# A change to a kernel

A Trainium2 kernel in raw Bass for eight cores. Each change is traced through the code before it is run; then its result is given, and at the end why.

## The inputs

From the reference program:

~~~python
kernel_name = 'mk_prb_d1_jaxref_1024_72dfa4'
~~~

The reference program's inputs, by name, type and shape, before any split over the cores:

~~~text
L0_attn_x: float32 [4, 4096, 1024]
L0_attn_qkv_w: float32 [1024, 3072]
L0_attn_qkv_b: float32 [3072]
L0_attn_rq_w: float32 [1024, 256]
L0_attn_rq_b: float32 [256]
L0_attn_rkv_w: float32 [1024, 512]
L0_attn_rkv_b: float32 [512]
L0_attn_rout_w: float32 [256, 1024]
L0_attn_rout_b: float32 [1024]
L0_attn_out_w: float32 [1024, 1024]
L0_attn_out_b: float32 [1024]
L0_attn_gl_w: float32 [64, 1]
L0_attn_gr_w: float32 [64, 1]
L0_ffn_w_gate: float32 [4096, 1024]
L0_ffn_w_up: float32 [4096, 1024]
L0_ffn_w_down: float32 [1024, 4096]
~~~

## The kernel

This version passes the check below. Parts that the changes do not touch are left out, as marked.

~~~python
import numpy as np
import ml_dtypes
from contextlib import ExitStack
import concourse.bass as bass
import concourse.mybir as mybir
from concourse.bass_utils import run_bass_kernel_spmd
from concourse.alu_op_type import AluOpType as Alu
F32 = mybir.dt.float32
BF16 = mybir.dt.bfloat16
F16 = mybir.dt.float16
I16 = mybir.dt.int16
FP8 = mybir.dt.float8e4
AFT = mybir.ActivationFunctionType
AX = mybir.AxisListType
D = 1024
S = 4096
B = 4
NH = 16
HD = 64
WIN = 128
LD = 256
LH = 4
NLAT = 64
INNER = 4096
T = 2048
NT = 16
NEG = -1.0e9
C_H = 12609024.0
H_OFF = 1536.0
EPS = 1e-5
ARENA0 = 23552
ARENA_CAP = 229376
NXB = 9
def build_nc():
    nc = bass.Bass("TRN2", target_bir_lowering=False)
    def din(name, shape, dt=F32):
        return nc.dram_tensor(name, list(shape), dt, kind="ExternalInput").ap()
# ... lines 38 to 45 left out
    wg_l = din("wg_l", [16, 128, 2048])
    wu_l = din("wu_l", [16, 128, 2048])
    wd_l = din("wd_l", [16, 128, 2048])
# ... lines 49 to 61 left out
    y = nc.dram_tensor("y", [T, D], F32, kind="ExternalOutput").ap()
    xq_scr = nc.dram_tensor("xq_scr", [NT, 128, D], BF16, kind="Internal").ap()
    attn_scr = nc.dram_tensor("attn_scr", [NT, 128, D], F32, kind="Internal").ap()
    def nbytes(shape, dt):
        size = 1 if dt == FP8 else 2 if dt in (BF16, F16) else 4
        return int(np.prod(shape[1:])) * size
    def AT(name, shape, dt, off):
        assert off % 32 == 0, (name, off)
        assert off + nbytes(shape, dt) <= ARENA_CAP - ARENA0, name
        t = nc.alloc_sbuf_tensor_at(name, list(shape), dt, offset=ARENA0 + off)
        return t.ap()
    cursor = [0]
    def NEXT(name, shape, dt):
        off = cursor[0]
        cursor[0] = (off + nbytes(shape, dt) + 31) // 32 * 32
        return AT(name, shape, dt, off)
    identb = NEXT("identb", [128, 128], BF16)
    identh = NEXT("identh", [128, 128], F16)
    sxr = NEXT("sxr", [128, NT], F32)
    gsc = NEXT("gsc", [128, NT], F32)
    usc = NEXT("usc", [128, NT], F32)
    wsc = NEXT("wsc", [128, 8], F32)
    absS = NEXT("absS", [128, 96], F32)
    stt = NEXT("stt", [128, 4], F32)
    wrow = NEXT("wrow", [128, 4], F32)
    onesf = NEXT("onesf", [128, 130], F32)
    am = NEXT("am", [128, 1], F32)
    t1 = NEXT("t1", [128, 1], F32)
    t3 = NEXT("t3", [128, 1], F32)
# ... lines 91 to 93 left out
    F0 = cursor[0]
# ... lines 95 to 102 left out
    glgr = NEXT("glgr", [128, 2, HD], F32)
    bvg = NEXT("bvg", [128, NH], F32)
    rbg = NEXT("rbg", [128, NH], F32)
    XN = NEXT("XN", [128, 17, 8, 128], BF16)
    Wqkv = NEXT("Wqkv", [128, 8, 3 * D], BF16)
    Wrq = NEXT("Wrq", [128, 8, LD], BF16)
    Wvg = NEXT("Wvg", [128, 8, NH], BF16)
    Wout = NEXT("Wout", [128, 8, D], BF16)
    RVO = NEXT("RVO", [128, 2, D], BF16)
# ... lines 112 to 118 left out
    P = NEXT("P", [128, 2, 4, 256], BF16)
    PT = NEXT("PT", [128, 2, 8, 128], BF16)
# ... lines 121 to 123 left out
    slabA = NEXT("slabA", [128, 4, 1024], F32)
# ... lines 125 to 163 left out
    pooledT = AT("pooledT", [128, 8, 64], BF16, CX0 + 6144)
    rvz = AT("rvz", [128, 2, 2, 64], BF16, CX0 + 8192)
    poolz = AT("poolz", [128, 196], BF16, CX0 + 8192 + 512)
    WG = AT("WG", [128, 8, INNER], FP8, F0)
    WU = AT("WU", [128, 8, INNER], FP8, F0 + 32768)
    WD = AT("WD", [128, 32, D], FP8, F0 + 65536)
    H = AT("H", [128, 3, INNER], F32, F0 + 98304)
    XQ = AT("XQ", [128, 4, 8, 128], BF16, F0 + 147456)
    slab = AT("slab", [128, 4, 2048], F32, F0 + 155648)
    xh = AT("xh", [128, 2, 32, 128], BF16, F0 + 155648)
    atl = AT("atl", [128, 2, D], F32, F0 + 172032)
    yb = AT("yb", [128, 2, D], F32, F0 + 180224)
    sg_sb = AT("sg_sb", [128, 2, 512], F32, F0 + 188416)
    outb = AT("outb", [128, D], F32, F0 + 192512)
    psum = nc.alloc_psum_tensor("psum", [128, 4096], F32).ap()
    pb = [psum[:, 512 * i:512 * i + 512] for i in range(8)]
    pd = psum[:, 2048:3072]
    es = ExitStack()
    def sem(name):
        return es.enter_context(nc.semaphore(name))
    def sem2(name):
        return [sem(name + "0"), sem(name + "1")]
# ... lines 186 to 189 left out
    def stage_start(e, n):
        e.wait_ge(pe_done, n)
        e.wait_ge(act_done, n)
        e.wait_ge(dve_done, n)
        e.wait_ge(pool_done, n)
    def stage_end(e, own):
        e.drain().then_inc(own, 1)
# ... lines 197 to 218 left out
    GROUPS = [list(range(0, 5))] + [list(range(a, a + 4))
                                    for a in range(5, 33, 4)]
    NG = len(GROUPS)
    def x_src(j):
        if j == 0:
            return x_halo[:, :]
        if j <= NT:
            return x_own[128 * (j - 1):128 * j, :]
        return x_other[128 * (j - 17):128 * (j - 16), :]
    def is_own(j):
        return 1 <= j <= NT
    def sp_ln(e):
# ... lines 231 to 233 left out
        for j in range(33):
# ... lines 235 to 246 left out
            if j == 8:
# ... lines 248 to 254 left out
                ]:
                    e.dma_start(out=dst, in_=src).then_inc(const_in, 16)
    def dve_ln(e):
        n = 0
        e.memset(onesf[:, 0:1], 1.0)
        e.memset(onesf[0:1, 1:130], 1.0)
        e.memset(wsc[:, :], 0.0).then_inc(ones_ready, 1)
        for g, js in enumerate(GROUPS):
            m = len(js)
# ... lines 264 to 345 left out
        def x_copy(j):
            e.wait_ge(xt_mm, j + 1)
            e.copy(XN[:, j, :, :].rearrange("p a n -> p (a n)"),
                   pb[j % 4].bitcast(BF16)).then_inc(x_evac, 1)
        def xq_copy(i):
            e.wait_ge(xqt_mm, i + 1)
            if i >= 4:
                e.wait_ge(xq_out[i % 4], 16 * (i // 4))
            e.activation(out=xqt[:, i % 4, :], in_=pb[6 + i % 2].bitcast(F16),
                         func=AFT.Copy, bias=-H_OFF).then_inc(xq_evac, 1)
# ... lines 356 to 467 left out
    ab_in = [sem("ab_in%d" % i) for i in range(4)]
    abs_done = sem("abs_done")
    abs_sum = sem("abs_sum")
    abs_tot = sem("abs_tot")
    abs_row = sem("abs_row")
    xr_in = sem2("xr_in")
    pl_evac = sem("pl_evac")
    pl_tr = sem("pl_tr")
# ... lines 476 to 487 left out
    rq_mm = sem("rq_mm")
    rq_evac = sem("rq_evac")
# ... lines 490 to 516 left out
    def s_view(p):
        return psum[:, 1024 * p:1024 * p + 1024].rearrange(
            "p (b h j) -> p h b j", b=2, h=4)
    def sp_attn(e):
        for t in range(NT):
            if t >= 2:
                e.wait_ge(o_evac, 2 * (t - 1))
            e.dma_start(out=xres[:, t % 2, :],
                        in_=x_own[128 * t:128 * t + 128, :]
                        ).then_inc(xr_in[t % 2], 16)
            for idx in range(6 * t, 6 * t + 6):
                mat, sl = divmod(idx, 32)
                src = (wg_l, wu_l, wd_l)[mat]
                if idx >= 4:
                    e.wait_ge(abs_done, idx - 3)
                e.dma_start(out=slabA[:, idx % 4, :],
                            in_=src[sl // 2, :, 1024 * (sl % 2):
                                    1024 * (sl % 2) + 1024]
                            ).then_inc(ab_in[idx % 4], 16)
    def pe_attn(e):
        def qk_chunk(bank, col, half, j):
            for oc in range(4):
                c0 = col + 512 * half + 128 * oc
                for kk in range(8):
                    inst = e.matmul(bank[:, 128 * oc:128 * oc + 128],
                                    Wqkv[:, kk, c0:c0 + 128], XN[:, j, kk, :],
                                    start=(kk == 0), stop=(kk == 7))
            return inst
        def v_chunk(bank, half, j):
            c0 = 2048 + 512 * half
            for kk in range(8):
                inst = e.matmul(bank[:, :], XN[:, j, kk, :],
                                Wqkv[:, kk, c0:c0 + 512],
                                start=(kk == 0), stop=(kk == 7))
            return inst
        def vgate_chunk(bank, j):
            for kk in range(8):
                inst = e.matmul(bank[:, 256:272], XN[:, j, kk, :],
                                Wvg[:, kk, :], start=(kk == 0),
                                stop=(kk == 7))
            return inst
        def rq_chunk(bank, j):
            for oc in range(2):
                for kk in range(8):
                    inst = e.matmul(bank[:, 128 * oc:128 * oc + 128],
                                    Wrq[:, kk, 128 * oc:128 * oc + 128],
                                    XN[:, j, kk, :], start=(kk == 0),
                                    stop=(kk == 7))
            return inst
# ... lines 566 to 585 left out
        def p_turn(t, g):
            bank = pb[4].bitcast(BF16)
            for i in range(4):
                for kc in range(2):
                    o = 128 * (2 * i + kc)
                    inst = e.transpose(bank[:, o:o + 128],
                                       P[:, g % 2, i, 128 * kc:128 * kc + 128],
                                       identb[:, :])
            inst.then_inc(t_mm, 1)
        def values(t, g):
            for i in range(4):
                h = 8 * (g // 2) + 2 * i + g % 2
                for kc in range(2):
                    inst = e.matmul(pb[5][:, 66 * i:66 * i + 66],
                                    PT[:, g % 2, 2 * i + kc, :],
                                    vext[:, (t + 1 - kc) % 3, h, :],
                                    start=(kc == 0), stop=(kc == 1))
            inst.then_inc(a_mm, 1)
        def remote(half):
            for pair in range(2):
                inst = e.matmul(pb[6 + half][:, :], lpT[:, pair, :],
                                RVO[:, pair, 512 * half:512 * half + 512],
                                start=(pair == 0), stop=(pair == 1))
            inst.then_inc(r_mm, 1)
# ... lines 610 to 613 left out
        bank = pb[4].bitcast(BF16)
# ... lines 615 to 655 left out
        for t in range(NT + 1):
# ... lines 657 to 774 left out
            if now:
# ... lines 776 to 779 left out
                if nxt:
                    rq_chunk(pb[7], t + 2)
                    vgate_chunk(pb[7], t + 2)
                for pair in range(2):
                    inst = e.matmul(pb[7][:, 272:288], lpT[:, pair, :],
                                    RVOg[:, pair, :], start=(pair == 0),
                                    stop=(pair == 1))
                inst.then_inc(rq_mm, 1)
        e.wait_ge(abs_sum, 1)
        e.matmul(pb[4][0:1, 0:3], onesf[:, 0:1], stt[:, 0:3],
                 start=True, stop=True).then_inc(abs_tot, 1)
        e.wait_ge(abs_row, 1)
        e.matmul(pb[5][:, 0:3], onesf[0:1, 1:129], wrow[0:1, 0:3],
                 start=True, stop=True).then_inc(abs_tot, 1)
    def dve_attn(e):
        def k_copy(bank, half, j):
            e.wait_ge(k_mm, 2 * j + half + 1)
            e.tensor_tensor(
                out=k_fm[:, j % 3, 4 * half:4 * half + 4, :],
                in0=bank.rearrange("p (a n) -> p a n", a=4),
                in1=qkb[:, 8 + 4 * half:12 + 4 * half].unsqueeze(
                    2).broadcast_to([128, 4, 128]),
                op=Alu.add).then_inc(k_evac, 1)
        def q_copy(bank, half, t):
            e.wait_ge(q_mm, 2 * t + half + 1)
            e.scalar_tensor_tensor(
                out=q_fm[:, t % 2, 4 * half:4 * half + 4, :],
                in0=bank.rearrange("p (a n) -> p a n", a=4), scalar=0.125,
                in1=qkb[:, 4 * half:4 * half + 4].unsqueeze(
                    2).broadcast_to([128, 4, 128]),
                op0=Alu.mult, op1=Alu.add).then_inc(q_evac, 1)
        def v_copy(bank, half, j):
            e.wait_ge(v_mm, 2 * j + half + 1)
            sl = slice(512 * half, 512 * half + 512)
            e.tensor_tensor(
                out=vext[:, j % 3, 8 * half:8 * half + 8, 0:64],
                in0=bank.rearrange("p (h d) -> p h d", h=8),
                in1=vb[:, sl].rearrange("p (h d) -> p h d", h=8),
                op=Alu.add).then_inc(v_evac, 1)
        def rq_copy(bank, n, j, q, g):
            e.wait_ge(rq_mm, n + 1)
            last = None
            if j is not None:
                last = e.tensor_tensor(out=vext[:, j % 3, :, 65],
                                       in0=bank[:, 256:272], in1=bvg[:, :],
                                       op=Alu.add)
            if g:
                last = e.tensor_tensor(out=rgl[:, :], in0=bank[:, 272:288],
                                       in1=rbg[:, :], op=Alu.add)
            if q:
                last = e.scalar_tensor_tensor(
                    out=rq_fm[:, :, :],
                    in0=bank[:, 0:256].rearrange("p (a n) -> p a n", a=2),
                    scalar=0.125, in1=rqb[:, :].unsqueeze(2).broadcast_to(
                        [128, 2, 128]), op0=Alu.mult, op1=Alu.add)
            last.then_inc(rq_evac, 1)
        def row_max(t, g):
            e.wait_ge(s_mm, 2 * t + g // 2 + 1)
            e.tensor_reduce(out=smax[:, g % 2, :], in_=s_view(g % 2),
                            axis=AX.XY, op=Alu.max,
                            negate=True).then_inc(mx_done, 1)
        def pt_copy(t, g):
            e.wait_ge(t_mm, 4 * t + g + 1)
            if 4 * t + g >= 2:
                e.wait_ge(a_mm, 4 * t + g - 1)
            e.tensor_copy(PT[:, g % 2, :, :].rearrange("p a n -> p (a n)"),
                          pb[4].bitcast(BF16)).then_inc(pt_evac, 1)
# ... lines 847 to 887 left out
        for pair in range(2):
# ... lines 889 to 896 left out
            e.tensor_reduce(
                out=zt[:, :],
                in_=obuf[:, 0, :].rearrange("p (h d) -> p h d", h=NH),
                axis=AX.X, op=Alu.add).then_inc(rvo_step, 1)
            e.wait_ge(rvo_step, 3 * pair + 2)
            e.tensor_copy(RVOg[:, pair, :], zt[:, :]).then_inc(rvo_step, 1)
        def o_copy(half, k):
            e.wait_ge(o_mm, 2 * k + half + 1)
            sl = slice(512 * half, 512 * half + 512)
            e.tensor_tensor(out=obuf[:, k % 2, sl], in0=pb[7 - half][:, :],
                            in1=xres[:, k % 2, sl],
                            op=Alu.add).then_inc(o_evac, 1)
        def r_copy(half, t):
            e.wait_ge(r_mm, 2 * t + half + 1)
            sl = slice(512 * half, 512 * half + 512)
            e.tensor_tensor(out=rem[:, sl], in0=pb[6 + half][:, :],
                            in1=routb[:, sl], op=Alu.add).then_inc(r_evac, 1)
        gs = 0
        for t in range(NT + 1):
            now = t < NT
            nxt = t + 1 < NT
            prev = t >= 1
            if prev:
                e.wait_ge(a_evac, 4 * t)
                e.reciprocal(out=rs[:, :],
                             in_=AVs[:, :, 64]).then_inc(gstep, 1)
# ... lines 923 to 938 left out
            if prev:
# ... lines 940 to 943 left out
                e.wait_ge(gstep, gs)
                e.reciprocal(out=zt[:, :], in_=et[:, :]).then_inc(gstep, 1)
                gs += 1
                e.wait_ge(gstep, gs)
# ... lines 948 to 952 left out
            if now:
                e.wait_ge(ls_mm, t + 1)
                lsc = pb[6][:, 0:256].rearrange("p (h l) -> p h l", h=4)
                e.tensor_reduce(out=lm[:, :], in_=lsc, axis=AX.X,
                                op=Alu.max).then_inc(lmx_done, 1)
                e.wait_ge(lmx_done, t + 1)
                e.tensor_tensor(out=lsf[:, :, :], in0=lsc,
# ... lines 960 to 963 left out
            if nxt:
                k_copy(pb[7], 0, t + 2)
            if prev:
                e.wait_ge(gstep, gs)
                if t >= 2:
                    e.wait_ge(mt_mm, 2 * (t - 1))
                e.tensor_tensor(
# ... lines 971 to 985 left out
            if now:
# ... lines 987 to 1008 left out
                if prev:
                    e.wait_ge(rq_mm, t + 2)
                e.tensor_copy(lpT[:, :, :].rearrange("p a n -> p (a n)"),
                              pb[4].bitcast(BF16)[:, 0:256]
# ... lines 1013 to 1020 left out
                o_copy(0, k)
                o_copy(1, k)
            if now:
                pt_copy(t, 2)
            if nxt:
                v_copy(pb[7], 0, t + 2)
            if now:
                r_copy(0, t)
                pt_copy(t, 3)
                r_copy(1, t)
            if nxt:
                v_copy(pb[6], 1, t + 2)
            if now:
                rq_copy(pb[7], t + 2, t + 2 if nxt else None, nxt, True)
        e.wait_ge(abs_done, 96)
        e.reduce_sum(stt[:, 0:1], absS[:, 0:32], axis=AX.X)
        e.reduce_sum(stt[:, 1:2], absS[:, 32:64], axis=AX.X)
        e.reduce_sum(stt[:, 2:3], absS[:, 64:96],
                     axis=AX.X).then_inc(abs_sum, 1)
        e.wait_ge(abs_tot, 1)
        e.tensor_copy(wrow[0:1, 0:3], pb[4][0:1, 0:3]).then_inc(abs_row, 1)
        e.wait_ge(abs_tot, 2)
        e.tensor_scalar(out=wsc[:, 3:6], in0=pb[5][:, 0:3],
                        scalar1=1.0 / (D * INNER), scalar2=1e-5,
                        op0=Alu.mult, op1=Alu.max).then_inc(gstep, 1)
        gs += 1
        e.wait_ge(gstep, gs)
        e.reciprocal(out=wsc[:, 0:3], in_=wsc[:, 3:6])
        e.tensor_scalar(out=gsc[:, :], in0=sxr[:, :], scalar1=wsc[:, 3:4],
                        scalar2=None, op0=Alu.mult)
        e.tensor_scalar(out=usc[:, :], in0=sxr[:, :], scalar1=wsc[:, 4:5],
                        scalar2=None, op0=Alu.mult)
    def act_attn(e):
        def slab_sum(idx):
            e.wait_ge(ab_in[idx % 4], 16 * (idx // 4 + 1))
            e.activation(out=slabA[:, idx % 4, :], in_=slabA[:, idx % 4, :],
                         func=AFT.Abs,
                         accum_out=absS[:, idx:idx + 1]).then_inc(abs_done, 1)
        def exps(t, g):
            n = 4 * t + g
            e.wait_ge(mx_done, n + 1)
            if n >= 2:
                e.wait_ge(t_mm, n - 1)
            for i in range(4):
                inst = e.activation(
                    out=P[:, g % 2, i, :].rearrange("p (b j) -> p b j", b=2),
                    in_=s_view(g % 2)[:, i, :, :], func=AFT.Exp,
                    bias=smax[:, g % 2, i:i + 1], scale=1.0)
            inst.then_inc(ex_done, 1)
        def values_copy(t, g):
            e.wait_ge(a_mm, 4 * t + g + 1)
            if g == 0 and t >= 1:
                e.wait_ge(m1_done, t)
            h0 = 8 * (g // 2) + g % 2
            e.copy(AVs[:, h0:h0 + 7:2, :],
                   pb[5][:, 0:264].rearrange("p (i c) -> p i c", i=4)
                   ).then_inc(a_evac, 1)
# ... lines 1078 to 1082 left out
        for t in range(NT + 1):
            now = t < NT
            prev = t >= 1
            if prev:
                e.wait_ge(z_gate, t)
                e.activation(out=et[:, :], in_=zt[:, :], func=AFT.Exp,
                             scale=-1.0).then_inc(e_gate, 1)
            if now:
                exps(t, 0)
                e.wait_ge(lsub, t + 1)
                e.activation(out=lsf[:, :, :], in_=lsf[:, :, :],
                             func=AFT.Exp).then_inc(lexp, 1)
                exps(t, 1)
                slab_sum(6 * t)
                values_copy(t, 0)
            if prev:
                for half in range(2):
# ... lines 1100 to 1105 left out
            if now:
                values_copy(t, 1)
                exps(t, 2)
                exps(t, 3)
                slab_sum(6 * t + 1)
                slab_sum(6 * t + 2)
                slab_sum(6 * t + 3)
                values_copy(t, 2)
                slab_sum(6 * t + 4)
                values_copy(t, 3)
                slab_sum(6 * t + 5)
    def pool_attn(e):
        for s in range(3):
            e.memset(vext[:, s, :, 64:65], 1.0)
        e.memset(rkz[:, :, :, :], 0.0)
        e.memset(rvz[:, :, :, :], 0.0).then_inc(init_ready, 1)
        for k in range(NT):
            e.wait_ge(o_evac, 2 * k + 2)
            e.dma_start(out=attn_scr[k, :, :],
                        in_=obuf[:, k % 2, :]).then_inc(o_out[k % 2], 16)
        e.wait_ge(o_out[0], 16 * 8)
        e.wait_ge(o_out[1], 16 * 8)
    GRP = 3
    slab_in = [sem("slab_in%d" % i) for i in range(4)]
    slab_round = sem("slab_round")
    slab_clip = sem("slab_clip")
    xqf_in = [sem("xqf_in%d" % i) for i in range(4)]
# ... lines 1133 to 1148 left out
    def gu_no(t, nt):
        return GRP * nt + t if t < GRP else 8 * t + nt
    def ht_no(t, g):
        return 4 * t + g
    def slab_ints(idx):
        return slab[:, idx % 4, :].bitcast(I16).rearrange(
            "p (n two) -> p n two", two=2)[:, :, 0]
    def sp_ffn(e):
        e.dma_start(out=outb[:, :], in_=outb_in[:, :]).then_inc(outb_ready, 16)
        for t in range(4):
            e.dma_start(out=XQ[:, t, :, :].rearrange("p a n -> p (a n)"),
                        in_=xq_scr[t, :, :]).then_inc(xqf_in[t], 16)
        for idx in range(48):
            mat, sl = divmod(idx, 32)
            if mat == 0:
                nt, piece = divmod(sl, 4)
                src = (wg_l, wu_l)[piece // 2][2 * nt + piece % 2, :, :]
            else:
                src = wd_l[sl, :, :]
            if idx >= 4:
                e.wait_ge(slab_clip, idx - 3)
            e.dma_start(out=slab[:, idx % 4, :],
                        in_=src).then_inc(slab_in[idx % 4], 16)
        e.wait_ge(slab_clip, 48)
        for k in range(NT):
            if k >= 2:
                e.wait_ge(fin_done, k - 1)
            e.dma_start(out=atl[:, k % 2, :],
                        in_=attn_scr[k, :, :]).then_inc(fin_in[k % 2], 16)
            t = k + 4
            if t < NT:
                e.wait_ge(u_mm, gu_no(k, 7) + 1)
                e.dma_start(out=XQ[:, t % 4, :, :].rearrange(
                    "p a n -> p (a n)"),
                    in_=xq_scr[t, :, :]).then_inc(xqf_in[t % 4], 16)
    def act_ffn(e):
        def round_slab(idx):
            mat = 2 if idx >= 32 else (idx % 4) // 2
            e.wait_ge(slab_in[idx % 4], 16 * (idx // 4 + 1))
            e.activation(out=slab_ints(idx), in_=slab[:, idx % 4, :],
                         func=AFT.Copy,
                         scale=wsc[:, mat:mat + 1]).then_inc(slab_round, 1)
        def silu(t, nt):
            i = gu_no(t, nt)
            e.wait_ge(g_mm, i + 1)
            if i >= 2:
                e.wait_ge(h_ready, i - 1)
            e.activation(out=sg_sb[:, i % 2, :], in_=pb[i % 2][:, :],
                         func=AFT.Silu,
                         scale=gsc[:, t:t + 1]).then_inc(silu_ready, 1)
        def round_h(t):
            e.wait_ge(hs_ready, t + 1)
            for g in range(4):
                hp = H[:, t % 3, 1024 * g:1024 * g + 1024]
                e.activation(out=hp, in_=hp, func=AFT.Copy,
                             scale=sh_t[:, t % 4:t % 4 + 1],
                             bias=C_H).then_inc(hround, 1)
        for idx in range(4):
            round_slab(idx)
        for nt in range(8):
            for idx in range(4 * nt + 4, 4 * nt + 8):
                round_slab(idx)
            for t in range(GRP):
                silu(t, nt)
        for idx in range(36, 48):
            round_slab(idx)
            if idx % 4 == 3:
                round_h((idx - 36) // 4)
        for t in range(GRP, NT):
            for nt in range(8):
                silu(t, nt)
                if nt == 1 and t > GRP:
                    round_h(t - 1)
        round_h(NT - 1)
    def dve_ffn(e):
        def clip_slab(idx):
            e.wait_ge(slab_round, idx + 1)
            ints = slab_ints(idx)
            if idx < 32:
                nt, piece = divmod(idx, 4)
                k0 = 4 * (piece % 2)
                dst = (WG, WU)[piece // 2][:, k0:k0 + 4,
                                           512 * nt:512 * nt + 512]
                ints = ints.rearrange("p (a n) -> p a n", a=4)
            else:
                dst = WD[:, 2 * (idx - 32):2 * (idx - 32) + 2, :]
                ints = ints.rearrange("p (a n) -> p a n", a=2)
            e.tensor_scalar(out=dst, in0=ints, scalar1=1.0, scalar2=-1.0,
                            op0=Alu.min, op1=Alu.max,
                            saturate=False).then_inc(slab_clip, 1)
        def evac_h(t, g):
            n = ht_no(t, g)
            e.wait_ge(ht_mm, n + 1)
            if g == 0 and t >= 2:
                e.wait_ge(d_mm, t - 1)
            e.tensor_scalar(
                out=xh[:, t % 2, 8 * g:8 * g + 8, :].rearrange(
                    "p a n -> p (a n)"),
                in0=pb[6 + n % 2].bitcast(F16), scalar1=H_OFF, scalar2=None,
                op0=Alu.subtract).then_inc(ht_evac, 1)
        def gated(t, nt):
            i = gu_no(t, nt)
            hp = H[:, t % 3, 512 * nt:512 * nt + 512]
            e.wait_ge(silu_ready, i + 1)
            e.wait_ge(u_mm, i + 1)
            e.scalar_tensor_tensor(
                out=hp, in0=pb[2 + i % 2][:, :], scalar=usc[:, t:t + 1],
                in1=sg_sb[:, i % 2, :], op0=Alu.mult,
                op1=Alu.mult).then_inc(h_ready, 1)
            e.wait_ge(h_ready, i + 1)
            e.reduce_max(hmax[:, 8 * t + nt:8 * t + nt + 1], hp, axis=AX.X,
                         apply_absolute_value=True).then_inc(hmax_ready, 1)
        def scales(t):
            e.wait_ge(hmax_ready, gu_no(t, 7) + 1)
            e.reduce_max(am[:, :], hmax[:, 8 * t:8 * t + 8],
                         axis=AX.X).then_inc(hs_step, 1)
            e.wait_ge(hs_step, 3 * t + 1)
            e.tensor_scalar(out=t1[:, :], in0=am[:, :], scalar1=1e-5,
                            scalar2=None, op0=Alu.max).then_inc(hs_step, 1)
            e.wait_ge(hs_step, 3 * t + 2)
            e.reciprocal(out=t3[:, :], in_=t1[:, :]).then_inc(hs_step, 1)
            e.tensor_scalar(out=dsc_t[:, t % 4:t % 4 + 1], in0=t1[:, :],
                            scalar1=wsc[:, 5:6], scalar2=1.0 / 127.0,
                            op0=Alu.mult, op1=Alu.mult)
            e.wait_ge(hs_step, 3 * t + 3)
            e.tensor_scalar(out=sh_t[:, t % 4:t % 4 + 1], in0=t3[:, :],
                            scalar1=127.0, scalar2=None,
                            op0=Alu.mult).then_inc(hs_ready, 1)
        def final(k):
            e.wait_ge(d_mm, k + 1)
            e.wait_ge(fin_bias, k + 1)
            if k >= 2:
                e.wait_ge(y_out[k % 2], 16 * (k // 2))
            e.scalar_tensor_tensor(
                out=yb[:, k % 2, :], in0=pd[:, :],
                scalar=dsc_t[:, k % 4:k % 4 + 1], in1=atl[:, k % 2, :],
                op0=Alu.mult, op1=Alu.add).then_inc(fin_done, 1)
        for idx in range(4):
            clip_slab(idx)
        for nt in range(8):
            for idx in range(4 * nt + 4, 4 * nt + 8):
                clip_slab(idx)
            for t in range(GRP):
                gated(t, nt)
        for t in range(GRP):
            scales(t)
        for idx in range(36, 48):
            clip_slab(idx)
        for t in range(GRP, NT):
            for g in range(4):
                evac_h(t - GRP, g)
# ... lines 1300 to 1309 left out
    def pe_ffn(e):
        def h_tr(t, g):
            n = ht_no(t, g)
            e.wait_ge(hround, 4 * t + g + 1)
            if n >= 2:
                e.wait_ge(ht_evac, n - 1)
            bank = pb[6 + n % 2].bitcast(F16)
            halves = H[:, t % 3, :].bitcast(F16).rearrange(
                "p (n two) -> p n two", two=2)
            for c in range(8):
                j = 1024 * g + 128 * c
                inst = e.transpose(bank[:, 128 * c:128 * c + 128],
                                   halves[:, j:j + 128, 0], identh[:, :])
            inst.then_inc(ht_mm, 1)
        def gate_up(t, nt):
            i = gu_no(t, nt)
            if i >= 2:
                e.wait_ge(silu_ready, i - 1)
                e.wait_ge(h_ready, i - 1)
            bg = pb[i % 2]
            bu = pb[2 + i % 2]
            sl = slice(512 * nt, 512 * nt + 512)
            for kk in range(8):
                gi = e.matmul(bg[:, :], XQ[:, t % 4, kk, :], WG[:, kk, sl],
                              start=(kk == 0), stop=(kk == 7))
                ui = e.matmul(bu[:, :], XQ[:, t % 4, kk, :], WU[:, kk, sl],
                              start=(kk == 0), stop=(kk == 7))
                if kk == 7:
                    gi.then_inc(g_mm, 1)
                    ui.then_inc(u_mm, 1)
        def down(k):
            e.wait_ge(ht_evac, ht_no(k, 3) + 1)
            if k >= 1:
                e.wait_ge(fin_done, k)
            for kc in range(32):
                e.matmul(pd[:, 0:512], xh[:, k % 2, kc, :], WD[:, kc, 0:512],
                         start=(kc == 0), stop=(kc == 31))
                inst = e.matmul(pd[:, 512:1024], xh[:, k % 2, kc, :],
                                WD[:, kc, 512:1024],
                                start=(kc == 0), stop=(kc == 31))
            inst.then_inc(d_mm, 1)
        for nt in range(8):
            e.wait_ge(slab_clip, 4 * nt + 4)
            for t in range(GRP):
                if nt == 0:
                    e.wait_ge(xqf_in[t], 16)
                gate_up(t, nt)
        e.wait_ge(slab_clip, 48)
        for t in range(GRP, NT):
            h_tr(t - GRP, 0)
            h_tr(t - GRP, 1)
# ... lines 1361 to 1371 left out
    def pool_ffn(e):
        e.wait_ge(outb_ready, 16)
        for k in range(NT):
            e.wait_ge(fin_in[k % 2], 16 * (k // 2 + 1))
            e.tensor_tensor(out=atl[:, k % 2, :], in0=atl[:, k % 2, :],
                            in1=outb[:, :], op=Alu.add).then_inc(fin_bias, 1)
            e.wait_ge(fin_done, k + 1)
            e.dma_start(out=y[128 * k:128 * k + 128, :],
                        in_=yb[:, k % 2, :]).then_inc(y_out[k % 2], 16)
        e.wait_ge(y_out[0], 16 * 8)
        e.wait_ge(y_out[1], 16 * 8)
    def sync_program(e):
        sp_ln(e)
        stage_start(e, 1)
        sp_attn(e)
        stage_start(e, 2)
        sp_ffn(e)
    def vector_program(e):
        dve_ln(e)
        stage_end(e, dve_done)
        stage_start(e, 1)
        dve_attn(e)
        stage_end(e, dve_done)
        stage_start(e, 2)
        dve_ffn(e)
    def scalar_program(e):
        act_ln(e)
        stage_end(e, act_done)
        stage_start(e, 1)
        act_attn(e)
        stage_end(e, act_done)
        stage_start(e, 2)
        act_ffn(e)
    def tensor_program(e):
        pe_ln(e)
        stage_end(e, pe_done)
        stage_start(e, 1)
        pe_attn(e)
        stage_end(e, pe_done)
        stage_start(e, 2)
        pe_ffn(e)
    def gpsimd_program(e):
        pool_ln(e)
        stage_end(e, pool_done)
        stage_start(e, 1)
        pool_attn(e)
        stage_end(e, pool_done)
        stage_start(e, 2)
        pool_ffn(e)
# ... lines 1421 to 1432 left out
    before = np.where(c >= r, 0.0, NEG)
# ... lines 1434 to 1468 left out
    def gate_up_slabs(m):
        t = m.T.reshape(2, 4, 128, 8, 512).transpose(3, 0, 2, 1, 4)
        return np.ascontiguousarray(t).reshape(16, 128, 2048)
    wg_l = gate_up_slabs(w_gate)
    wu_l = gate_up_slabs(w_up)
    wd_l = np.ascontiguousarray(
        w_down.T.reshape(16, 2, 128, 1024).transpose(0, 2, 1, 3)
    ).reshape(16, 128, 2048)
    def rows(b):
        return np.ascontiguousarray(np.broadcast_to(b, (128, b.size)))
    def columns(b):
        return np.ascontiguousarray(b.reshape(-1, 128).T)
# ... lines 1481 to 1513 left out
def kernel(**inputs):
    in_maps = _build_inputs(inputs)
    if _nc_cache[0] is None:
        _nc_cache[0] = build_nc()
    nc = _nc_cache[0]
    res = run_bass_kernel_spmd(nc, in_maps, core_ids=list(range(8)))
    out = np.empty((B, S, D), np.float32)
    for core in range(8):
        b, h = core // 2, core % 2
        out[b, 2048 * h:2048 * h + 2048] = res.results[core]["y"]
    return out
~~~

## The check

Each version is built for the chip and then run in the instruction-level simulator with its race detector on. The run must end, and the outputs must be finite and agree with the reference within bounds. A version can fail by a data race, a semaphore race, a deadlock, NaN or inf, wrong values, a read of memory that it has not written, or a refusal by the build. The simulator fills memory that was never written with NaN and refuses most reads of bytes that still belong to an earlier tile.

## Change 1, to the kernel above

~~~diff
--- before.py
+++ after.py
@@ -83,8 +83,7 @@
     wsc = NEXT("wsc", [128, 8], F32)
     absS = NEXT("absS", [128, 96], F32)
     stt = NEXT("stt", [128, 4], F32)
-    wrow = NEXT("wrow", [128, 4], F32)
-    onesf = NEXT("onesf", [128, 130], F32)
+    onesf = NEXT("onesf", [128, 128], F32)
     am = NEXT("am", [128, 1], F32)
     t1 = NEXT("t1", [128, 1], F32)
     t3 = NEXT("t3", [128, 1], F32)
@@ -103,6 +102,7 @@
     glgr = NEXT("glgr", [128, 2, HD], F32)
     bvg = NEXT("bvg", [128, NH], F32)
     rbg = NEXT("rbg", [128, NH], F32)
+    XN0 = cursor[0]
     XN = NEXT("XN", [128, 17, 8, 128], BF16)
     Wqkv = NEXT("Wqkv", [128, 8, 3 * D], BF16)
     Wrq = NEXT("Wrq", [128, 8, LD], BF16)
@@ -164,17 +164,19 @@
     pooledT = AT("pooledT", [128, 8, 64], BF16, CX0 + 6144)
     rvz = AT("rvz", [128, 2, 2, 64], BF16, CX0 + 8192)
     poolz = AT("poolz", [128, 196], BF16, CX0 + 8192 + 512)
-    WG = AT("WG", [128, 8, INNER], FP8, F0)
-    WU = AT("WU", [128, 8, INNER], FP8, F0 + 32768)
-    WD = AT("WD", [128, 32, D], FP8, F0 + 65536)
-    H = AT("H", [128, 3, INNER], F32, F0 + 98304)
-    XQ = AT("XQ", [128, 4, 8, 128], BF16, F0 + 147456)
-    slab = AT("slab", [128, 4, 2048], F32, F0 + 155648)
-    xh = AT("xh", [128, 2, 32, 128], BF16, F0 + 155648)
-    atl = AT("atl", [128, 2, D], F32, F0 + 172032)
-    yb = AT("yb", [128, 2, D], F32, F0 + 180224)
-    sg_sb = AT("sg_sb", [128, 2, 512], F32, F0 + 188416)
-    outb = AT("outb", [128, D], F32, F0 + 192512)
+    WD = AT("WD", [128, 32, D], FP8, XN0)
+    XQ = AT("XQ", [128, 4, 8, 128], BF16, F0)
+    assert F0 + 8192 <= XN0
+    F1 = XN0 + 34816
+    WG = AT("WG", [128, 8, 8, 512], FP8, F1)
+    WU = AT("WU", [128, 8, 8, 512], FP8, F1 + 32768)
+    H = AT("H", [128, 3, INNER], F32, F1 + 65536)
+    slab = AT("slab", [128, 8, 1024], F32, F1 + 114688)
+    xh = AT("xh", [128, 2, 32, 128], BF16, F1 + 114688)
+    atl = AT("atl", [128, 2, D], F32, F1 + 131072)
+    yb = AT("yb", [128, 2, D], F32, F1 + 139264)
+    sg_sb = AT("sg_sb", [128, 2, 512], F32, F1 + 147456)
+    outb = AT("outb", [128, D], F32, F1 + 151552)
     psum = nc.alloc_psum_tensor("psum", [128, 4096], F32).ap()
     pb = [psum[:, 512 * i:512 * i + 512] for i in range(8)]
     pd = psum[:, 2048:3072]
@@ -256,8 +258,7 @@
                     e.dma_start(out=dst, in_=src).then_inc(const_in, 16)
     def dve_ln(e):
         n = 0
-        e.memset(onesf[:, 0:1], 1.0)
-        e.memset(onesf[0:1, 1:130], 1.0)
+        e.memset(onesf[:, :], 1.0)
         e.memset(wsc[:, :], 0.0).then_inc(ones_ready, 1)
         for g, js in enumerate(GROUPS):
             m = len(js)
@@ -469,7 +470,9 @@
     abs_done = sem("abs_done")
     abs_sum = sem("abs_sum")
     abs_tot = sem("abs_tot")
-    abs_row = sem("abs_row")
+    wd_scale = sem("wd_scale")
+    wd_round = sem("wd_round")
+    wd_clip = sem("wd_clip")
     xr_in = sem2("xr_in")
     pl_evac = sem("pl_evac")
     pl_tr = sem("pl_tr")
@@ -517,6 +520,16 @@
     def s_view(p):
         return psum[:, 1024 * p:1024 * p + 1024].rearrange(
             "p (b h j) -> p h b j", b=2, h=4)
+    SPLIT = [(8, 0)] * 6 + [(4, 4)] * 7 + [(8, 0), (4, 4), (8, 0)]
+    ABS0 = [sum(a for a, c in SPLIT[:t]) for t in range(NT + 1)]
+    CNV0 = [sum(c for a, c in SPLIT[:t]) for t in range(NT + 1)]
+    assert ABS0[NT] == 96 and CNV0[NT] == 32
+    def half_slab(m, sl):
+        src = (wd_l, wg_l, wu_l)[m]
+        return src[sl // 2, :, 1024 * (sl % 2):1024 * (sl % 2) + 1024]
+    def slab_ints(buf):
+        return buf.bitcast(I16).rearrange(
+            "p (n two) -> p n two", two=2)[:, :, 0]
     def sp_attn(e):
         for t in range(NT):
             if t >= 2:
@@ -524,15 +537,20 @@
             e.dma_start(out=xres[:, t % 2, :],
                         in_=x_own[128 * t:128 * t + 128, :]
                         ).then_inc(xr_in[t % 2], 16)
-            for idx in range(6 * t, 6 * t + 6):
-                mat, sl = divmod(idx, 32)
-                src = (wg_l, wu_l, wd_l)[mat]
-                if idx >= 4:
-                    e.wait_ge(abs_done, idx - 3)
-                e.dma_start(out=slabA[:, idx % 4, :],
-                            in_=src[sl // 2, :, 1024 * (sl % 2):
-                                    1024 * (sl % 2) + 1024]
-                            ).then_inc(ab_in[idx % 4], 16)
+            for p in range(8 * t, 8 * t + 8):
+                if p >= 4:
+                    u, k = divmod(p - 4, 8)
+                    if k < SPLIT[u][0]:
+                        e.wait_ge(abs_done, ABS0[u] + k + 1)
+                    else:
+                        e.wait_ge(wd_clip, CNV0[u] + k - SPLIT[u][0] + 1)
+                k = p - 8 * t
+                if k < SPLIT[t][0]:
+                    m, sl = divmod(ABS0[t] + k, 32)
+                else:
+                    m, sl = 0, CNV0[t] + k - SPLIT[t][0]
+                e.dma_start(out=slabA[:, p % 4, :], in_=half_slab(m, sl)
+                            ).then_inc(ab_in[p % 4], 16)
     def pe_attn(e):
         def qk_chunk(bank, col, half, j):
             for oc in range(4):
@@ -780,16 +798,17 @@
                 if nxt:
                     rq_chunk(pb[7], t + 2)
                     vgate_chunk(pb[7], t + 2)
+                if t == 5:
+                    e.wait_ge(abs_sum, 1)
+                    e.matmul(pb[7][:, 288:289], onesf[:, :], stt[:, 0:1],
+                             start=True, stop=True)
                 for pair in range(2):
                     inst = e.matmul(pb[7][:, 272:288], lpT[:, pair, :],
                                     RVOg[:, pair, :], start=(pair == 0),
                                     stop=(pair == 1))
                 inst.then_inc(rq_mm, 1)
-        e.wait_ge(abs_sum, 1)
-        e.matmul(pb[4][0:1, 0:3], onesf[:, 0:1], stt[:, 0:3],
-                 start=True, stop=True).then_inc(abs_tot, 1)
-        e.wait_ge(abs_row, 1)
-        e.matmul(pb[5][:, 0:3], onesf[0:1, 1:129], wrow[0:1, 0:3],
+        e.wait_ge(abs_sum, 2)
+        e.matmul(pb[4][:, 0:2], onesf[:, :], stt[:, 1:3],
                  start=True, stop=True).then_inc(abs_tot, 1)
     def dve_attn(e):
         def k_copy(bank, half, j):
@@ -823,6 +842,10 @@
                 last = e.tensor_tensor(out=vext[:, j % 3, :, 65],
                                        in0=bank[:, 256:272], in1=bvg[:, :],
                                        op=Alu.add)
+            if n == 7:
+                e.tensor_scalar(out=wsc[:, 3:4], in0=bank[:, 288:289],
+                                scalar1=1.0 / (D * INNER), scalar2=1e-5,
+                                op0=Alu.mult, op1=Alu.max)
             if g:
                 last = e.tensor_tensor(out=rgl[:, :], in0=bank[:, 272:288],
                                        in1=rbg[:, :], op=Alu.add)
@@ -833,6 +856,10 @@
                     scalar=0.125, in1=rqb[:, :].unsqueeze(2).broadcast_to(
                         [128, 2, 128]), op0=Alu.mult, op1=Alu.add)
             last.then_inc(rq_evac, 1)
+            if n == 7:
+                e.wait_ge(rq_evac, n + 1)
+                e.reciprocal(out=wsc[:, 0:1],
+                             in_=wsc[:, 3:4]).then_inc(wd_scale, 1)
         def row_max(t, g):
             e.wait_ge(s_mm, 2 * t + g // 2 + 1)
             e.tensor_reduce(out=smax[:, g % 2, :], in_=s_view(g % 2),
@@ -911,11 +938,26 @@
             sl = slice(512 * half, 512 * half + 512)
             e.tensor_tensor(out=rem[:, sl], in0=pb[6 + half][:, :],
                             in1=routb[:, sl], op=Alu.add).then_inc(r_evac, 1)
+        def wd_clips(t, k0, k1):
+            for k in range(k0, min(k1, SPLIT[t][1])):
+                c = CNV0[t] + k
+                p = 8 * t + SPLIT[t][0] + k
+                e.wait_ge(rq_mm, c // 2 + 1)
+                e.wait_ge(wd_round, c + 1)
+                e.tensor_scalar(out=WD[:, c, :],
+                                in0=slab_ints(slabA[:, p % 4, :]),
+                                scalar1=1.0, scalar2=-1.0, op0=Alu.min,
+                                op1=Alu.max, saturate=False
+                                ).then_inc(wd_clip, 1)
         gs = 0
         for t in range(NT + 1):
             now = t < NT
             nxt = t + 1 < NT
             prev = t >= 1
+            if t == 5:
+                e.wait_ge(abs_done, 32)
+                e.reduce_sum(stt[:, 0:1], absS[:, 0:32],
+                             axis=AX.X).then_inc(abs_sum, 1)
             if prev:
                 e.wait_ge(a_evac, 4 * t)
                 e.reciprocal(out=rs[:, :],
@@ -964,6 +1006,7 @@
             if nxt:
                 k_copy(pb[7], 0, t + 2)
             if prev:
+                wd_clips(t - 1, 2, 4)
                 e.wait_ge(gstep, gs)
                 if t >= 2:
                     e.wait_ge(mt_mm, 2 * (t - 1))
@@ -1022,40 +1065,47 @@
                 o_copy(1, k)
             if now:
                 pt_copy(t, 2)
+                wd_clips(t, 0, 1)
             if nxt:
                 v_copy(pb[7], 0, t + 2)
             if now:
                 r_copy(0, t)
                 pt_copy(t, 3)
                 r_copy(1, t)
+                wd_clips(t, 1, 2)
             if nxt:
                 v_copy(pb[6], 1, t + 2)
             if now:
                 rq_copy(pb[7], t + 2, t + 2 if nxt else None, nxt, True)
         e.wait_ge(abs_done, 96)
-        e.reduce_sum(stt[:, 0:1], absS[:, 0:32], axis=AX.X)
         e.reduce_sum(stt[:, 1:2], absS[:, 32:64], axis=AX.X)
         e.reduce_sum(stt[:, 2:3], absS[:, 64:96],
                      axis=AX.X).then_inc(abs_sum, 1)
         e.wait_ge(abs_tot, 1)
-        e.tensor_copy(wrow[0:1, 0:3], pb[4][0:1, 0:3]).then_inc(abs_row, 1)
-        e.wait_ge(abs_tot, 2)
-        e.tensor_scalar(out=wsc[:, 3:6], in0=pb[5][:, 0:3],
+        e.tensor_scalar(out=wsc[:, 4:6], in0=pb[4][:, 0:2],
                         scalar1=1.0 / (D * INNER), scalar2=1e-5,
                         op0=Alu.mult, op1=Alu.max).then_inc(gstep, 1)
         gs += 1
         e.wait_ge(gstep, gs)
-        e.reciprocal(out=wsc[:, 0:3], in_=wsc[:, 3:6])
-        e.tensor_scalar(out=gsc[:, :], in0=sxr[:, :], scalar1=wsc[:, 3:4],
+        e.reciprocal(out=wsc[:, 1:3], in_=wsc[:, 4:6])
+        e.tensor_scalar(out=gsc[:, :], in0=sxr[:, :], scalar1=wsc[:, 4:5],
                         scalar2=None, op0=Alu.mult)
-        e.tensor_scalar(out=usc[:, :], in0=sxr[:, :], scalar1=wsc[:, 4:5],
+        e.tensor_scalar(out=usc[:, :], in0=sxr[:, :], scalar1=wsc[:, 5:6],
                         scalar2=None, op0=Alu.mult)
     def act_attn(e):
-        def slab_sum(idx):
-            e.wait_ge(ab_in[idx % 4], 16 * (idx // 4 + 1))
-            e.activation(out=slabA[:, idx % 4, :], in_=slabA[:, idx % 4, :],
-                         func=AFT.Abs,
-                         accum_out=absS[:, idx:idx + 1]).then_inc(abs_done, 1)
+        def piece(t, k):
+            p = 8 * t + k
+            buf = slabA[:, p % 4, :]
+            e.wait_ge(ab_in[p % 4], 16 * (p // 4 + 1))
+            if k < SPLIT[t][0]:
+                idx = ABS0[t] + k
+                e.activation(out=buf, in_=buf, func=AFT.Abs,
+                             accum_out=absS[:, idx:idx + 1]
+                             ).then_inc(abs_done, 1)
+            else:
+                e.wait_ge(wd_scale, 1)
+                e.activation(out=slab_ints(buf), in_=buf, func=AFT.Copy,
+                             scale=wsc[:, 0:1]).then_inc(wd_round, 1)
         def exps(t, g):
             n = 4 * t + g
             e.wait_ge(mx_done, n + 1)
@@ -1093,7 +1143,8 @@
                 e.activation(out=lsf[:, :, :], in_=lsf[:, :, :],
                              func=AFT.Exp).then_inc(lexp, 1)
                 exps(t, 1)
-                slab_sum(6 * t)
+                piece(t, 0)
+                piece(t, 1)
                 values_copy(t, 0)
             if prev:
                 for half in range(2):
@@ -1107,13 +1158,14 @@
                 values_copy(t, 1)
                 exps(t, 2)
                 exps(t, 3)
-                slab_sum(6 * t + 1)
-                slab_sum(6 * t + 2)
-                slab_sum(6 * t + 3)
+                piece(t, 2)
+                piece(t, 3)
+                piece(t, 4)
                 values_copy(t, 2)
-                slab_sum(6 * t + 4)
+                piece(t, 5)
                 values_copy(t, 3)
-                slab_sum(6 * t + 5)
+                piece(t, 6)
+                piece(t, 7)
     def pool_attn(e):
         for s in range(3):
             e.memset(vext[:, s, :, 64:65], 1.0)
@@ -1126,7 +1178,7 @@
         e.wait_ge(o_out[0], 16 * 8)
         e.wait_ge(o_out[1], 16 * 8)
     GRP = 3
-    slab_in = [sem("slab_in%d" % i) for i in range(4)]
+    slab_in = [sem("slab_in%d" % i) for i in range(8)]
     slab_round = sem("slab_round")
     slab_clip = sem("slab_clip")
     xqf_in = [sem("xqf_in%d" % i) for i in range(4)]
@@ -1150,26 +1202,19 @@
         return GRP * nt + t if t < GRP else 8 * t + nt
     def ht_no(t, g):
         return 4 * t + g
-    def slab_ints(idx):
-        return slab[:, idx % 4, :].bitcast(I16).rearrange(
-            "p (n two) -> p n two", two=2)[:, :, 0]
     def sp_ffn(e):
         e.dma_start(out=outb[:, :], in_=outb_in[:, :]).then_inc(outb_ready, 16)
         for t in range(4):
             e.dma_start(out=XQ[:, t, :, :].rearrange("p a n -> p (a n)"),
                         in_=xq_scr[t, :, :]).then_inc(xqf_in[t], 16)
-        for idx in range(48):
-            mat, sl = divmod(idx, 32)
-            if mat == 0:
-                nt, piece = divmod(sl, 4)
-                src = (wg_l, wu_l)[piece // 2][2 * nt + piece % 2, :, :]
-            else:
-                src = wd_l[sl, :, :]
-            if idx >= 4:
-                e.wait_ge(slab_clip, idx - 3)
-            e.dma_start(out=slab[:, idx % 4, :],
-                        in_=src).then_inc(slab_in[idx % 4], 16)
-        e.wait_ge(slab_clip, 48)
+        for idx in range(64):
+            nt, q = divmod(idx, 8)
+            if idx >= 8:
+                e.wait_ge(slab_clip, idx - 7)
+            e.dma_start(out=slab[:, idx % 8, :],
+                        in_=half_slab(1 + q // 4, 4 * nt + q % 4)
+                        ).then_inc(slab_in[idx % 8], 16)
+        e.wait_ge(slab_clip, 64)
         for k in range(NT):
             if k >= 2:
                 e.wait_ge(fin_done, k - 1)
@@ -1183,11 +1228,12 @@
                     in_=xq_scr[t, :, :]).then_inc(xqf_in[t % 4], 16)
     def act_ffn(e):
         def round_slab(idx):
-            mat = 2 if idx >= 32 else (idx % 4) // 2
-            e.wait_ge(slab_in[idx % 4], 16 * (idx // 4 + 1))
-            e.activation(out=slab_ints(idx), in_=slab[:, idx % 4, :],
-                         func=AFT.Copy,
-                         scale=wsc[:, mat:mat + 1]).then_inc(slab_round, 1)
+            buf = slab[:, idx % 8, :]
+            e.wait_ge(slab_in[idx % 8], 16 * (idx // 8 + 1))
+            e.activation(out=slab_ints(buf), in_=buf, func=AFT.Copy,
+                         scale=wsc[:, 1 + (idx % 8) // 4:
+                                   2 + (idx % 8) // 4]
+                         ).then_inc(slab_round, 1)
         def silu(t, nt):
             i = gu_no(t, nt)
             e.wait_ge(g_mm, i + 1)
@@ -1203,17 +1249,16 @@
                 e.activation(out=hp, in_=hp, func=AFT.Copy,
                              scale=sh_t[:, t % 4:t % 4 + 1],
                              bias=C_H).then_inc(hround, 1)
-        for idx in range(4):
+        for idx in range(8):
             round_slab(idx)
         for nt in range(8):
-            for idx in range(4 * nt + 4, 4 * nt + 8):
-                round_slab(idx)
             for t in range(GRP):
+                if nt < 7:
+                    for q in range(8 * t // 3, 8 * (t + 1) // 3):
+                        round_slab(8 * nt + 8 + q)
                 silu(t, nt)
-        for idx in range(36, 48):
-            round_slab(idx)
-            if idx % 4 == 3:
-                round_h((idx - 36) // 4)
+        for t in range(GRP):
+            round_h(t)
         for t in range(GRP, NT):
             for nt in range(8):
                 silu(t, nt)
@@ -1223,19 +1268,14 @@
     def dve_ffn(e):
         def clip_slab(idx):
             e.wait_ge(slab_round, idx + 1)
-            ints = slab_ints(idx)
-            if idx < 32:
-                nt, piece = divmod(idx, 4)
-                k0 = 4 * (piece % 2)
-                dst = (WG, WU)[piece // 2][:, k0:k0 + 4,
-                                           512 * nt:512 * nt + 512]
-                ints = ints.rearrange("p (a n) -> p a n", a=4)
-            else:
-                dst = WD[:, 2 * (idx - 32):2 * (idx - 32) + 2, :]
-                ints = ints.rearrange("p (a n) -> p a n", a=2)
-            e.tensor_scalar(out=dst, in0=ints, scalar1=1.0, scalar2=-1.0,
-                            op0=Alu.min, op1=Alu.max,
-                            saturate=False).then_inc(slab_clip, 1)
+            nt, q = divmod(idx, 8)
+            k0 = 2 * (q % 4)
+            e.tensor_scalar(
+                out=(WG, WU)[q // 4][:, nt, k0:k0 + 2, :],
+                in0=slab_ints(slab[:, idx % 8, :]).rearrange(
+                    "p (a n) -> p a n", a=2), scalar1=1.0, scalar2=-1.0,
+                op0=Alu.min, op1=Alu.max, saturate=False
+                ).then_inc(slab_clip, 1)
         def evac_h(t, g):
             n = ht_no(t, g)
             e.wait_ge(ht_mm, n + 1)
@@ -1268,7 +1308,7 @@
             e.wait_ge(hs_step, 3 * t + 2)
             e.reciprocal(out=t3[:, :], in_=t1[:, :]).then_inc(hs_step, 1)
             e.tensor_scalar(out=dsc_t[:, t % 4:t % 4 + 1], in0=t1[:, :],
-                            scalar1=wsc[:, 5:6], scalar2=1.0 / 127.0,
+                            scalar1=wsc[:, 3:4], scalar2=1.0 / 127.0,
                             op0=Alu.mult, op1=Alu.mult)
             e.wait_ge(hs_step, 3 * t + 3)
             e.tensor_scalar(out=sh_t[:, t % 4:t % 4 + 1], in0=t3[:, :],
@@ -1283,17 +1323,16 @@
                 out=yb[:, k % 2, :], in0=pd[:, :],
                 scalar=dsc_t[:, k % 4:k % 4 + 1], in1=atl[:, k % 2, :],
                 op0=Alu.mult, op1=Alu.add).then_inc(fin_done, 1)
-        for idx in range(4):
+        for idx in range(8):
             clip_slab(idx)
         for nt in range(8):
-            for idx in range(4 * nt + 4, 4 * nt + 8):
-                clip_slab(idx)
             for t in range(GRP):
+                if nt < 7:
+                    for q in range(8 * t // 3, 8 * (t + 1) // 3):
+                        clip_slab(8 * nt + 8 + q)
                 gated(t, nt)
         for t in range(GRP):
             scales(t)
-        for idx in range(36, 48):
-            clip_slab(idx)
         for t in range(GRP, NT):
             for g in range(4):
                 evac_h(t - GRP, g)
@@ -1328,11 +1367,10 @@
                 e.wait_ge(h_ready, i - 1)
             bg = pb[i % 2]
             bu = pb[2 + i % 2]
-            sl = slice(512 * nt, 512 * nt + 512)
             for kk in range(8):
-                gi = e.matmul(bg[:, :], XQ[:, t % 4, kk, :], WG[:, kk, sl],
+                gi = e.matmul(bg[:, :], XQ[:, t % 4, kk, :], WG[:, nt, kk, :],
                               start=(kk == 0), stop=(kk == 7))
-                ui = e.matmul(bu[:, :], XQ[:, t % 4, kk, :], WU[:, kk, sl],
+                ui = e.matmul(bu[:, :], XQ[:, t % 4, kk, :], WU[:, nt, kk, :],
                               start=(kk == 0), stop=(kk == 7))
                 if kk == 7:
                     gi.then_inc(g_mm, 1)
@@ -1349,12 +1387,11 @@
                                 start=(kc == 0), stop=(kc == 31))
             inst.then_inc(d_mm, 1)
         for nt in range(8):
-            e.wait_ge(slab_clip, 4 * nt + 4)
+            e.wait_ge(slab_clip, 8 * nt + 8)
             for t in range(GRP):
                 if nt == 0:
                     e.wait_ge(xqf_in[t], 16)
                 gate_up(t, nt)
-        e.wait_ge(slab_clip, 48)
         for t in range(GRP, NT):
             h_tr(t - GRP, 0)
             h_tr(t - GRP, 1)
~~~

### Trace

1. Inventory, in diff order.
   - `wrow` goes, `onesf` becomes [128,128], `XN0` is recorded.
   - Stage-2 layout: `WD` on `XN`, `XQ` at `F0`, the rest from `F1 = XN0 + 34816`. `WG`/`WU` become [128,8,8,512] and `slab` becomes 8 buffers of 1024.
   - `dve_ln` memsets all of `onesf`.
   - Semaphores: `abs_row` out; `wd_scale`, `wd_round`, `wd_clip` in; `slab_in` goes from 4 to 8.
   - `SPLIT`/`ABS0`/`CNV0`, `half_slab` and a shared `slab_ints` are added.
   - `sp_attn` loads 8 pieces per tile.
   - `pe_attn` gains a matmul into pb[7] column 288 at t == 5, and its two tail matmuls become one into pb[4].
   - `dve_attn` gains the n == 7 scale, `wd_clips` and an early `reduce_sum`; its tail changes.
   - `act_attn`: `piece` replaces `slab_sum`.
   - The FFN now handles 64 slabs, gate/up only; PE loses the `slab_clip` 48 wait.

2. Do the piece totals match? `SPLIT` gives t=0..5: 48 abs; t=6..12: 28 abs and 28 conversions; t=13: 8; t=14: 4 and 4; t=15: 8. That is 96 and 32, as asserted. `half_slab` orders wd, wg, wu, so `absS` 0:32 is wd, 32:64 wg, 64:96 wu. Hence `wsc` 3, 4, 5 are the wd, wg, wu means and 0, 1, 2 their reciprocals. `gsc` takes 4:5, `usc` 5:6, `dsc_t` 3:4, and rounding takes 0 for wd and `1 + (idx % 8) // 4` for gate/up. All renumbered together.

3. Can `slabA` be overwritten early? Piece p uses slot p % 4, and SP waits for p-4.
   - p=4 waits `abs_done` 1.
   - p=56 (t=7, k=0) has p-4=52, u=6, k=4, so it waits `wd_clip` 1. p=59 waits `wd_clip` 4.
   - p=60 has u=7, k=0 and waits `abs_done` ABS0[7]+1 = 53.
   - p=127 has u=15, k=3 and waits `abs_done` 88+4 = 92.

   A clip waits `wd_round`, so slot release also follows ACT's in-place rounding. `ab_in[p%4]` reaches 16*(p//4+1), with one load per slot in flight. The full multiple of 16 is thus unambiguous.

4. Does `WD` destroy live `XN` bytes? Row c covers XN0+1024c to +1024; tile j occupies XN0+2048j. So c touches tile c//2, and `e.wait_ge(rq_mm, c // 2 + 1)` guards it. `rq_copy(pb[7], t + 2, ...)` waits `rq_mm` t+3, after `rq_chunk(pb[7], t + 2)`, so count j+1 covers tile j. c=0 falls at t=6, c=15 (CNV0[9]+3) at t=10, c=31 at t=15 needing 16, which t=13 supplies. The pre-loop counts and the q/k/v call sites are partly left out, but tiles written trail the tile in use by at least one iteration, and PE matmuls complete in order. Closed on the printed lines.

5. Does the early scale path hang?
   - ABS0[4]=32, so ACT reaches `abs_done` 32 at the end of its iteration 3.
   - DVE waits for it at the start of iteration 5, then raises `abs_sum` to 1.
   - PE waits for that late in its iteration 5. DVE finishes iteration 5 with n=7 and raises `wd_scale`.
   - ACT first needs it at `piece(6, 4)`.

   Each wait looks back to an earlier point.

6. Does the column-288 matmul hurt pb[7]? It runs after the rq and vgate groups have stopped and before the 272:288 group starts. By the Trainium skill's PSUM page, `start` clears written-bits over the bank, not data; no open group is lost. The `inst.then_inc(rq_mm, 1)` follows it on PE, so DVE's `rq_mm` 8 wait covers the read. The read precedes `last.then_inc(rq_evac, 1)`. Lines 776 to 779, holding the bank's preceding waits, are left out; the existing rq columns need the same bank free.

7. Is `wsc[:, 0:1]` computed from a stale `wsc[:, 3:4]`? The VectorE page warns that same-engine read-after-write needs a semaphore. The code has `e.wait_ge(rq_evac, n + 1)` on an increment from a later DVE instruction in a strict FIFO, then the reciprocal with `wd_scale`. Count 8 at n=7 agrees with one increment per `rq_copy`. The final `wsc` 4:6 write has its own `gstep` wait. The tail never touches column 0 or 3.

8. Can the new DVE waits form a cycle with ACT and SP? Take t=6 and t=7.
   - `wd_clips(6, 0, 1)` needs `piece(6, 4)`, behind `exps(6, 3)` on ACT. No `row_max` appears between `pt_copy(t, 2)` and `pt_copy(t, 3)`, and `pt_copy(t, 3)` needs exps 3, so its `row_max` lies earlier.
   - `piece(6, 4)` is p=52, loaded after `abs_done` for p=48.
   - `wd_clips(6, 1, 2)` needs `piece(6, 5)` behind `values_copy(6, 2)`, whose `pt_copy` has passed.
   - In iteration 7 ACT's `piece(7, 0)` and `piece(7, 1)` need `wd_clip` 1 and 2, made in iteration 6.
   - `piece(7, 2)` needs `wd_clip` 3, which DVE makes right after `k_copy(pb[7], 0, 9)`. That needs only `piece(6, 6)`, while ACT's earlier exps and `lexp` come before `piece(7, 2)`.
   - At t=13 the loads wait on the clips of t=12, issued by `wd_clips(12, 2, 4)` in DVE's iteration 13.

   Parts of DVE's and PE's loops are left out, but no printed wait points forward.

9. Tail: PE waits `abs_sum` 2 and writes pb[4][:, 0:2] with a [128,128] ones operand, so every partition receives the sums without `wrow`. DVE reads after `abs_tot` 1, the only increment. `onesf` was filled in stage 0. `abs_sum` 2 follows DVE's last loop, including the o_copy of tile 15.

10. FFN layout: `H` is F1+65536 to 114688; `slab` 114688 to 147456; `xh`, `atl`, `yb` lie within it; `sg_sb` to 151552; `outb` ends at 155648. `atl` loads follow `slab_clip` 64; `xh` and `yb` are written by DVE after its own clips. `WD` and `XQ` end before `F1`. The end is XN0+190464 against 205824, so XN0 may be at most 15360. Lines 91-93 and 95-102 are left out, so neither that total nor `F0 + 8192 <= XN0` can be formed; this stays a small build risk.

11. FFN indices: q splits as 0-1, 2-4, 5-7 over t=0,1,2. Slab idx=0 loads wg_l[0] first half into `WG[:, 0, 0:2]`; idx=13 (nt=1, q=5) loads wu_l[2] second half, kk 2:4; idx=63 loads wu_l[15] second half, kk 6:8. This matches the host's transpose. SP waits `slab_clip` idx-7, PE waits 8nt+8, last 64. ACT and DVE use the same interleaving, and slabs for nt+1 depend only on clips already in order. The removed 48 wait guarded `WD`, now finished before `stage_start(e, 2)`.

12. Forecast: no fault followed from the printed lines. The riskiest access is DVE's `WD` write over `XN` during attention, closed by `e.wait_ge(rq_mm, c // 2 + 1)`. The residual risk is in unseen allocation sizes and left-out waits. The version is expected to pass.

Verdict before the run: it passes the check (chance of passing: 84 in 100).

### Result

The version passed the check. It also gave the right result on a Trainium2 chip.

## Why change 1 passed

A near version deadlocked:

~~~text
DeadlockException: Deadlock detected!
simulate(): machine quiescent with 5 timeline(s) still parked — deadlock:
  Core 0: DVE waits for ACT, ACT waits for PE, PE waits for DVE.
  Core 0: DVE is stuck at I-1642 (EventSemaphore, just before kernel.py:947): wd_round (Sem146) is 1 and must be >= 2. ACT I-4191 (Activation, kernel.py:1107) would add 1, but comes 4 instructions after I-4187, where ACT is stuck; 30 more instructions would add to it.
[cut]
~~~

From that version to this one:

~~~diff
--- before.py
+++ after.py
@@ -1007,4 +1007,5 @@
                 k_copy(pb[7], 0, t + 2)
             if prev:
+                wd_clips(t - 1, 2, 4)
                 e.wait_ge(gstep, gs)
                 if t >= 2:
@@ -1064,18 +1065,17 @@
                 o_copy(1, k)
             if now:
-                wd_clips(t, 0, 2)
                 pt_copy(t, 2)
+                wd_clips(t, 0, 1)
             if nxt:
                 v_copy(pb[7], 0, t + 2)
             if now:
-                wd_clips(t, 2, 3)
                 r_copy(0, t)
                 pt_copy(t, 3)
                 r_copy(1, t)
+                wd_clips(t, 1, 2)
             if nxt:
                 v_copy(pb[6], 1, t + 2)
             if now:
                 rq_copy(pb[7], t + 2, t + 2 if nxt else None, nxt, True)
-                wd_clips(t, 3, 4)
         e.wait_ge(abs_done, 96)
         e.reduce_sum(stt[:, 1:2], absS[:, 32:64], axis=AX.X)
~~~

The riskiest place is where the vector program waits for `wd_round`. Each conversion is rounded by ACT inside its attention tile, so DVE must not wait for a piece that ACT reaches only after DVE's own next `pt_copy`.

In ACT's order `piece(t, 5)` follows `values_copy(t, 2)`. That waits `a_mm`, PE's value product for group 2, which needs the `PT` that `pt_copy(t, 2)` evacuates.

The near version put `wd_clips(t, 0, 2)` before `pt_copy(t, 2)`. Its second clip is c = 1 at t = 6 and needs `wd_round` 2, the count in the message. The release is `piece(6, 5)`, which is I-4191, the activation that adds the second count. I-4187 is the `a_mm` wait of `values_copy(6, 2)`: the message says that ACT waits for PE, this is the only wait on PE between `piece(6, 4)` and `piece(6, 5)`, and the copy, two waits and the activation make the four steps. The 1 present, the 1 pending and 30 more make the 32 conversions. So DVE waits for ACT, ACT for PE, PE for DVE.

Here only `wd_clips(t, 0, 1)` stands near `pt_copy(t, 2)`, and after it. `wd_clips(t, 1, 2)` follows `pt_copy(t, 3)`, and `wd_clips(t - 1, 2, 4)` runs in the next iteration, past `e.wait_ge(a_evac, 4 * t)`. Every clip then waits on work whose `pt_copy` is already issued. The rule comes from the code's own orders and the message.

The trace in hindsight. The forecast was right. Step 8 decided it: `wd_clips(6, 1, 2)` waits for `piece(6, 5)` behind `values_copy(6, 2)`, "whose `pt_copy` has passed". That is exactly the order the near version broke. One clause of step 8 is inexact: the first four loads of t=13 wait for `wd_clip` 25 to 28, and only the last two come from `wd_clips(12, 2, 4)` in iteration 13, while 25 and 26 come from `wd_clips(12, 0, 1)` and `wd_clips(12, 1, 2)` in iteration 12. That does not change its conclusion. The counts of steps 2, 3, 4, 5, 10 and 11 recount correctly.

Steps 4, 6, 8 and 10 leaned on left-out lines: the pre-loop `rq_mm` counts and q/k/v call sites, pb[7]'s earlier waits, the unseen parts of the loops, and the sizes before `XN0`. The build settles step 10: `F0 + 8192 <= XN0` held and the end at XN0+190464 fitted within 205824. The check found no race or deadlock in the other places, and the separate chip run gave the right result.

To carry over. When a side job shared between two engines is threaded into an existing pipeline, list each engine's issue order and check, for every new wait, that the producer's earlier waits in its queue need nothing the waiter issues later.
